# A change to a kernel

A Trainium2 kernel in raw Bass. Each change is traced through the code before it is run; then its result is given, and at the end why.

## The inputs

From the reference program:

~~~python
kernel_name = 'mk_macaron_d1_jaxref_r8_69a2a2'
_drawn_inputs = setup_inputs
def setup_inputs(seed: int=0):
    np.random.seed(seed)
    _w = jnp.asarray
    def _L0_attn_setup():
        import jax, jax.numpy as jnp
        import numpy as np
        COSINE_SIM_SCALE = 8.0
        LN_EPS = 1e-05
        HEADS = 8
        def _l2norm(t, eps=1e-12):
            return t * jax.lax.rsqrt(jnp.sum(t * t, axis=-1, keepdims=True) + eps)
        key = jax.random.key(seed)
        k1, k2, k3 = jax.random.split(key, 3)
        b, n, dim = (2, 256, 128)
        inner = 64
        return {'x': jax.random.normal(k1, (b, n, dim), dtype=jnp.float32), 'ln_w': jnp.ones((dim,), dtype=jnp.float32), 'ln_b': jnp.zeros((dim,), dtype=jnp.float32), 'w_qkv': jax.random.normal(k2, (dim, 3 * inner), dtype=jnp.float32) * 0.02, 'w_out': jax.random.normal(k3, (inner, dim), dtype=jnp.float32) * 0.02}
    _L0_attn_in = _L0_attn_setup()
    def _L0_ffn_setup():
        import jax, jax.numpy as jnp
        import numpy as np
        TEMPERATURE = 0.5
        CAPACITY_FACTOR = 1.25
        TOP_K = 1
        key = jax.random.key(seed)
        ks = jax.random.split(key, 5)
        B, S, D, H, E = (4, 256, 128, 256, 8)
        s = 0.02
        return {'x': jax.random.normal(ks[0], (B, S, D), jnp.float32), 'gate_w': jax.random.normal(ks[1], (E, D), jnp.float32) * s, 'gate_b': jnp.zeros((E,), jnp.float32), 'rms_w': jnp.ones((E,), jnp.float32), 'w1': jax.random.normal(ks[2], (E, D, H), jnp.float32) * s, 'b1': jnp.zeros((E, H), jnp.float32), 'w2': jax.random.normal(ks[3], (E, H, D), jnp.float32) * s, 'b2': jnp.zeros((E, D), jnp.float32)}
    _L0_ffn_in = _L0_ffn_setup()
    _d = {'L0_attn_x': _L0_attn_in['x'], 'L0_attn_ln_w': _L0_attn_in['ln_w'], 'L0_attn_ln_b': _L0_attn_in['ln_b'], 'L0_attn_w_qkv': _L0_attn_in['w_qkv'], 'L0_attn_w_out': _L0_attn_in['w_out'], 'L0_ffn_gate_w': _L0_ffn_in['gate_w'], 'L0_ffn_gate_b': _L0_ffn_in['gate_b'], 'L0_ffn_rms_w': _L0_ffn_in['rms_w'], 'L0_ffn_w1': _L0_ffn_in['w1'], 'L0_ffn_b1': _L0_ffn_in['b1'], 'L0_ffn_w2': _L0_ffn_in['w2'], 'L0_ffn_b2': _L0_ffn_in['b2']}
    _x0 = _d['L0_attn_x']
    _d['L0_attn_x'] = jax.random.normal(jax.random.fold_in(jax.random.key(seed), 1), (2, 1024, 128), dtype=_x0.dtype)
    del _x0
    return _d
def setup_inputs(seed=0):
    import zlib
    import numpy as np
    out = dict(_drawn_inputs(seed))
    spreads = {'L0_attn_ln_w': (1.0, 0.6),
     'L0_attn_ln_b': (0.0, 0.8),
     'L0_ffn_gate_b': (0.0, 0.8),
     'L0_ffn_rms_w': (1.0, 0.6),
     'L0_ffn_b1': (0.0, 0.1),
     'L0_ffn_b2': (0.0, 0.1)}
    factors = {'L0_attn_w_qkv': 4.813, 'L0_attn_w_out': 4.617, 'L0_ffn_gate_w': 8.0}
    for name, (base, spread) in spreads.items():
        noise = np.random.default_rng([zlib.crc32(name.encode()), seed]).standard_normal(out[name].shape)
        drawn = base * np.exp(spread * noise) if base else spread * noise
        out[name] = jnp.asarray(drawn.astype(out[name].dtype))
    for name, factor in factors.items():
        out[name] = (out[name] * factor).astype(out[name].dtype)
    return out
~~~

## The kernel

This version passes the check below. Parts that the changes do not touch are left out, as marked.

~~~python
from contextlib import ExitStack
import concourse.bass as bass
import numpy as np
from concourse import mybir
from concourse.alu_op_type import AluOpType as ALU
P = 128
BATCH, SEQ, DIM = 2, 1024, 128
TOKENS = BATCH * SEQ
TILES = TOKENS // P
GROUP_TILES = 4
GROUP = GROUP_TILES * P
GROUPS = TOKENS // GROUP
EXPERTS, HIDDEN = 8, 256
CHUNKS = EXPERTS * HIDDEN // P
WEIGHT_PARTS = 4
PART = CHUNKS * P // WEIGHT_PARTS
WARM_UP = 12
LAG = 3
RING = 4
VECTOR_ROUNDS = ((1, 2, 5, 7, 11, 13, 15), (1, 3, 6, 7, 12, 13, 15))
# ... lines 21 to 28 left out
S_SETS = 3
P_SLOTS = 8
PV_LAG = 3
FFN, ATT = 0, 1
Q_GROUPS = SEQ // GROUP
# ... lines 34 to 37 left out
          qk_copy=1, qk_sums=0, qk_guesses=1, qk_high=9, qk_transpose=12, q_copy=11, k_copy=12)
AT_LAST = dict(AT, ln_aggregate=5, ln_copy=7, residual=(0, 0), gate_product=5, gate_shift=10, att_stats=(3, 6),
               att_normalise=(8, 9), att_transpose=12, att_copy=12, att_qkv=13, qk_copy=3, qk_guesses=2,
               qk_high=10, q_copy=12, first_scores=12)
AT_FIRST = dict(AT, gate_product=8, gate_logits=8, gate_shift=12, gate_tanh=13, gate_weight=14)
# ... lines 43 to 48 stand in the diff
def score_items(q_group):
    full = [[(kt, 0, GROUP, 0)] for kt in range(GROUP_TILES * q_group)]
    d = GROUP_TILES * q_group
    diagonal = [[(d, 0, 512, 0)], [(d + 1, 128, 384, 0), (d + 3, 384, 128, 384)], [(d + 2, 256, 256, 0)]]
    return full + diagonal
def build(nc, x, ln_w, ln_b, w_qkv, w_out, gate_w, gate_b, rms_w, w1, b1, w2, b2, out):
# ... lines 55 to 58 left out
    x_d = x.rearrange("b (t p) d -> p (b t) d", p=P)
    out_d = out.rearrange("b (t p) d -> p (b t) d", p=P)
    ctx = ExitStack()
    with ctx:
        def sb(name, shape, dt=f32):
            return ctx.enter_context(nc.sbuf_tensor(name, shape, dt))
        def sem(name):
            return ctx.enter_context(nc.semaphore(name))
        x_sb = sb("x_sb", [P, TILES, DIM])
        xT_hi = sb("xT_hi", [P, TOKENS], f32r)
        xT_lo = sb("xT_lo", [P, TOKENS], f32r)
        xf = sb("xf", [P, 2, GROUP])
        w_raw = sb("w_raw", [P, 2 * CHUNKS * P])
        w1_raw, w2_raw = w_raw[:, 0:CHUNKS * P], w_raw[:, CHUNKS * P:2 * CHUNKS * P]
        w1_hi = sb("w1_hi", [P, CHUNKS * P], f32r)
        w1_lo = sb("w1_lo", [P, CHUNKS * P], f32r)
        w2_hi = sb("w2_hi", [P, CHUNKS * P], f32r)
        w2_lo = sb("w2_lo", [P, CHUNKS * P], f32r)
        h = sb("h", [P, RING, GROUP])
        h_hi = sb("h_hi", [P, RING, GROUP], f32r)
        h_lo = sb("h_lo", [P, RING, GROUP], f32r)
        yT = sb("yT", [P, GROUP])
# ... lines 81 to 87 left out
        ident = sb("ident", [P, P])
        ident16 = sb("ident16", [P, P], f16)
        ones = sb("ones", [P, P])
# ... lines 91 to 97 left out
        xn = sb("xn", [P, 2, GROUP_TILES, DIM])
# ... lines 99 to 118 left out
        probs = sb("probs", [P, P_SLOTS, 2, GROUP])
        oT = sb("oT", [P, GROUP])
        rden = sb("rden", [P, GROUP_TILES, 4])
        o_tok = sb("o_tok", [P, GROUP_TILES, INNER])
        o_feat = sb("o_feat", [INNER, GROUP])
        ps = ctx.enter_context(nc.psum_tensor("ps", [P, 8, GROUP], f32))
        x_in = [sem(f"x_in{g}") for g in range(GROUPS)]
        small_in, b2_in, rows_in, wqkv_in, wout_in = (sem(n) for n in ("small_in", "b2_in", "rows_in", "wqkv_in", "wout_in"))
        w1_in = [sem(f"w1_in{k}") for k in range(WEIGHT_PARTS)]
        w2_in = [sem(f"w2_in{k}") for k in range(WEIGHT_PARTS)]
# ... lines 129 to 134 stand in the diff
            [sem(f"{n}_{kind}") for kind in ("ffn", "att")]
            for n in ("bn_done", "mv_done", "var_done", "rstd_done", "xn_done", "ln_t", "xf_done"))
        hi_done, xT_ready = sem("hi_done"), sem("xT_ready")
        gate_mm, gate_logits_done, gate_self, gate_rms_done, gate_shifted, gate_tanh_done, gate_ready = (
            sem(n) for n in ("gate_mm", "gate_logits_done", "gate_self", "gate_rms_done", "gate_shifted", "gate_tanh_done",
                             "gate_ready"))
        up_done, gelu_done, h_hi_done, split_done, down_done = (
            sem(n) for n in ("up_done", "gelu_done", "h_hi_done", "split_done", "down_done"))
        y_evac, y_t, resid = sem("y_evac"), sem("y_t"), sem("resid")
        qkv_mm, qkv_copied, sq_done, seed_done, newton_done, qkn_done, hi16_done, stack_done, stack_t, qT_done, kT_done = (
            sem(n) for n in ("qkv_mm", "qkv_copied", "sq_done", "seed_done", "newton_done", "qkn_done", "hi16_done",
                             "stack_done", "stack_t", "qT_done", "kT_done"))
        scores_done, exp_done, mask_done, pv_done = (sem(n) for n in ("scores_done", "exp_done", "mask_done", "pv_done"))
        v_zero = sem("v_zero")
        o_copied, rden_done = sem("o_copied"), sem("rden_done")
        job_filled, job_emptied = sem("job_filled"), sem("job_emptied")
        units = [(b, qg, quad) for b in range(BATCH) for qg in range(Q_GROUPS) for quad in range(QUADS)]
        steps = []
        for u, (b, qg, quad) in enumerate(units):
            items = score_items(qg)
            for k, item in enumerate(items):
                for pair in range(2):
                    steps.append(dict(unit=u, b=b, qg=qg, quad=quad, pair=pair, item=item, first=(k == 0),
                                      last=(k == len(items) - 1), local=k,
                                      diagonal=any(kt >= GROUP_TILES * qg for kt, *_ in item)))
# ... lines 160 to 164 left out
        quads_until_unit = [max(i for i, st in enumerate(steps) if st["unit"] == u) // 2 + 1 for u in range(len(units))]
        last_quad = [n - 1 for n in quads_until_unit]
        halves = ((0, 1), (2, 3))
# ... lines 168 to 189 left out
        def vector_rounds(layer, c):
            return c in VECTOR_ROUNDS[layer]
        def rounded_until(layer, F, c):
            first, second = (len(chunks) for chunks in VECTOR_ROUNDS)
            here = sum(i <= c for i in VECTOR_ROUNDS[layer])
            return first * F + here if layer == 0 else second * F + (first - second) * GROUPS + here
# ... lines 196 to 206 left out
        def qkv_banks(p):
            return (BANK_LN, BANK_QT) if p == LAST - 1 else (BANK_QT, BANK_KT)
# ... lines 209 to 223 left out
        def low_features(eng, g):
            part = ds(g * GROUP, GROUP)
            eng.tensor_tensor(xT_lo[:, part], xf[:, FFN, :], xT_hi[:, part].bitcast(f32), ALU.subtract).then_inc(xT_ready, 1)
# ... lines 227 to 245 left out
        def low_parts(eng, p):
            eng.wait_ge(hi16_done, 2 * p + 2)
            for stack, which, at in ((q_stack, 0, 2 * HEAD_DIM), (k_stack, 1, HEAD_DIM)):
                eng.tensor_tensor(stack[:, :, at:at + HEAD_DIM], qkn[:, which, :, :], stack[:, :, 0:HEAD_DIM],
                                  ALU.subtract).then_inc(stack_done, 1)
        block = ctx.enter_context(nc.Block())
        @block.sync
# ... lines 253 to 259 stand in the diff
            def load_w2(k):
                sp.dma_start(w2_raw[:, PART * k:PART * k + PART].rearrange("p (c d) -> p c d", c=4),
                             w2_v[:, 4 * k:4 * k + 4, :]).then_inc(w2_in[k], 16)
            load_w1(0)
            sp.dma_start(small[0:CHUNKS, :], b1.rearrange("e (c p) -> (e c) p", p=P)).then_inc(small_in, 16)
            sp.dma_start(small[CHUNKS:CHUNKS + 1, :], ln_w.unsqueeze(0)).then_inc(small_in, 16)
            sp.dma_start(small[CHUNKS + 1:CHUNKS + 2, :], ln_b.unsqueeze(0)).then_inc(small_in, 16)
            sp.dma_start(small[CHUNKS + 2:SMALL, :], gate_w).then_inc(small_in, 16)
            sp.dma_start(b2_sb[:, :], b2).then_inc(b2_in, 16)
# ... lines 269 to 272 left out
            sp.dma_start(gate_b_row[:, :], gate_b.partition_broadcast(P)).then_inc(rows_in, 16)
            sp.dma_start(rms_w_row[:, :], rms_w.partition_broadcast(P)).then_inc(rows_in, 16)
# ... lines 275 to 277 left out
            for g in range(1, GROUPS):
                sp.dma_start(x_sb[:, 4 * g:4 * g + 4, :], x_d[:, 4 * g:4 * g + 4, :]).then_inc(x_in[g], 16)
            sp.dma_start(wqkv_sb[:, :], w_qkv).then_inc(wqkv_in, 16)
            sp.dma_start(wout_sb[:, :], w_out).then_inc(wout_in, 16)
            for g in range(GROUPS):
                for tiles in (halves if g == LAST else (range(GROUP_TILES),)):
                    t0, t1 = 4 * g + tiles[0], 4 * g + tiles[-1] + 1
                    sp.wait_ge(resid, GROUP_TILES * GROUPS + t1)
                    sp.dma_start(out_d[:, t0:t1, :], x_sb[:, t0:t1, :]).then_inc(out_stored, 16)
            sp.wait_ge(out_stored, 16 * (GROUPS + 1))
        @block.tensor
        def _(pe):
            def ln_transpose(kind, n, others):
                at_start = isinstance(n, int) and n == 0 and kind == FFN
                if not at_start:
                    pe.wait_ge(xn_done[kind], GROUP_TILES * n + GROUP_TILES)
                pe.wait_ge(xf_done[kind], n)
                pe.wait_ge(xf_done[1 - kind], others)
# ... lines 296 to 302 stand in the diff
                pe.wait_ge(gate_logits_done, F)
                for i in range(GROUP_TILES):
# ... lines 305 to 329 stand in the diff
                    pe.wait_ge(xf_done[FFN], ln_groups)
                    if att_groups:
                        pe.wait_ge(xf_done[ATT], att_groups)
                else:
                    pe.wait_ge(qkv_copied, LAST)
                for i in range(GROUP_TILES):
                    m = pe.transpose(ps[:, bank, P * i:P * i + P], yT[:, P * i:P * i + P], ident[:, :])
                m.then_inc(y_t, 1)
            def ffn_group(layer, g):
                F = GROUPS * layer + g
                last = isinstance(g, int) and g == LAST
                first = isinstance(g, int) and g == 0
                operands = layer == 0
# ... lines 343 to 361 stand in the diff
                        fill(len(jobs) - 4 + c // 2)
                    if c == at["gate_product"]:
                        if operands and g >= 3:
                            pe.wait_ge(kT_done, g - 2)
                        if operands and g >= 2:
                            pe.wait_ge(qkv_copied, g - 1)
                        if layer == 1 and first:
                            pe.wait_ge(job_emptied, len(jobs))
                        gate_product(F)
                    if operands and last and c == at["first_scores"]:
                        pe.wait_ge(qT_done, 1)
                        pe.wait_ge(kT_done, 1)
                        pe.wait_ge(gelu_done, CHUNKS * GROUPS - 2)
                        scores(0)
                    if c == at["ln_transpose"] and not last:
                        if layer or not first:
                            pe.wait_ge(resid, GROUP_TILES * F)
                        ln_transpose(FFN, F + 1, max(g - 1, 0) if layer == 0 else LAST)
# ... lines 380 to 386 left out
            def qkv_products(p):
                if p == 0:
                    pe.wait_ge(wqkv_in, 16)
                pe.wait_ge(xf_done[ATT], p + 1)
# ... lines 391 to 396 left out
                for i in range(GROUP_TILES):
                    m = pe.matmul(ps[:, qkv_banks(p)[i // 2], 192 * (i % 2):192 * (i % 2) + 192], xf[:, ATT, P * i:P * i + P],
                                  wqkv_sb[:, :], start=True, stop=True)
                m.then_inc(qkv_mm, 1)
            def transpose_stack(stack, bank):
                dst = ps[:, bank, :].bitcast(f16)
                for quad in range(QUADS):
                    for i in range(GROUP_TILES):
                        src = stack[:, HEADS * i + 4 * quad:HEADS * i + 4 * quad + 4, :].rearrange("p h r -> p (h r)")
                        m = pe.transpose(dst[:, GROUP * quad + P * i:GROUP * quad + P * i + P], src, ident16[:, :])
# ... lines 407 to 428 left out
            def pv(k):
                s = 2 * k
                st = steps[s]
                bank = output_bank(st["unit"])
                if st["first"] and st["unit"] == 0:
                    pe.wait_ge(kT_done, LAST - 1)
                if st["first"] and st["unit"] == 1:
                    pe.wait_ge(resid, GROUP_TILES * GROUPS)
                if st["first"] and st["unit"] > 1:
                    pe.wait_ge(job_emptied, sum(at < k for at, *_ in jobs))
# ... lines 439 to 442 left out
                for n, (kt, q0, width, at) in enumerate(st["item"]):
                    for j in range(4):
                        m = pe.matmul(ps[ROW * j:ROW * j + ROW, bank, q0:q0 + width],
                                      v_ones[:, SEQ // P * st["b"] + kt, 4 * st["quad"] + j, :],
                                      probs[:, (s + j // 2) % P_SLOTS, j % 2, at:at + width],
                                      start=(st["first"] and n == 0), stop=(st["last"] and n == len(st["item"]) - 1))
                m.then_inc(pv_done, 1)
            def fill(n):
                _, kind, arg = jobs[n]
                bank = ps[:, job_bank(n), :]
                if n:
                    pe.wait_ge(job_emptied, n)
                tiles = [slice(P * i, P * i + P) for i in range(GROUP_TILES)]
# ... lines 456 to 458 left out
                elif kind in ("ln", "ffn_ln"):
                    norm = ATT if kind == "ln" else FFN
                    pe.wait_ge(xn_done[norm], GROUP_TILES * (LAST + 1 if kind == "ln" else GROUPS + 1))
                    for i, tile in enumerate(tiles):
                        m = pe.transpose(bank[:, tile], xn[:, norm, i, :], ident[:, :])
                elif kind == "qk":
                    for tile in tiles:
                        m = pe.matmul(bank[:, tile], xf[:, ATT, tile], wqkv_sb[:, 0:2 * INNER], start=True, stop=True)
                elif kind == "v":
                    for i, tile in enumerate(tiles):
                        m = pe.matmul(bank[:, INNER * i:INNER * i + INNER], xf[:, ATT, tile],
                                      wqkv_sb[:, 2 * INNER:3 * INNER], start=True, stop=True)
                elif kind == "rows":
                    pe.wait_ge(o_copied, arg + 1)
                    for tile in tiles:
                        m = pe.transpose(bank[:, tile], oT[:, tile], ident[:, :])
                elif kind == "features":
                    for i, tile in enumerate(tiles):
                        m = pe.transpose(bank[0:INNER, tile], o_tok[:, i, :], ident[:, :])
                elif kind == "project":
# ... lines 479 to 498 stand in the diff
            next_job = 0
            for k in range(quad_steps + PV_LAG):
                if k < quad_steps:
                    st = steps[2 * k]
                    if st["first"]:
# ... lines 504 to 508 left out
                    for s in (2 * k, 2 * k + 1):
                        if s == 0:
                            continue
                        if s < S_SETS:
                            if s == 1:
                                pe.wait_ge(gelu_done, CHUNKS * GROUPS)
                            else:
                                pe.wait_ge(qkv_copied, LAST)
                                pe.wait_ge(y_evac, GROUPS)
                                pe.wait_ge(xf_done[FFN], GROUPS)
                        scores(s)
                    if k == 0:
# ... lines 521 to 530 stand in the diff
                        next_job += 1
            ffn_groups(nc.tensor, 1, lambda g: ffn_group(1, g))
            for half, bank in enumerate((BANK_YT, BANK_YT_LAST)):
                pe.wait_ge(y_evac, 2 * GROUPS + half)
                if half == 0:
                    pe.wait_ge(xf_done[FFN], 2 * GROUPS)
                for i in halves[half]:
                    m = pe.transpose(ps[:, bank, P * i:P * i + P], yT[:, P * i:P * i + P], ident[:, :])
                m.then_inc(y_t, 1)
        @block.scalar
        def _(act):
            def ffn_features(layer, F, g):
                act.wait_ge(ln_t[FFN], F + 1 - layer)
                act.wait_ge(xT_ready, F)
                act.wait_ge(gate_mm, F)
                nc.scalar.activation(xf[:, FFN, :], ps[:, BANK_LN, :], ACT.Copy).then_inc(xf_done[FFN], 1)
                act.wait_ge(xf_done[FFN], F + 1)
                nc.scalar.activation(xT_hi[:, ds(g * GROUP, GROUP)], xf[:, FFN, :], ACT.Copy).then_inc(hi_done, 1)
            def affine_features(p):
                act.wait_ge(ln_t[ATT], p + 1)
                act.wait_ge(qkv_mm, p)
                nc.scalar.activation(xf[:, ATT, :], ps[:, BANK_LN, :], ACT.Identity, bias=cols[:, COL_LNB:COL_LNB + 1],
                                     scale=cols[:, COL_LNW:COL_LNW + 1]).then_inc(xf_done[ATT], 1)
            def qkv_halves(p):
                return [(half, ps[:, qkv_banks(p)[half], 0:384].rearrange("p (t c) -> p t c", t=2)) for half in range(2)]
            def square_qk(p):
                act.wait_ge(qkv_mm, p + 1)
                act.wait_ge(seed_done, SEED_OPS * p)
                for half, qkv in qkv_halves(p):
                    nc.scalar.activation(sq[:, 2 * half:2 * half + 2, :], qkv[:, :, 0:2 * INNER], ACT.Square).then_inc(sq_done, 1)
            def copy_qkv(p):
                act.wait_ge(qkn_done, 2 * p)
                for half, qkv in qkv_halves(p):
                    nc.scalar.activation(qk_raw[:, 2 * half:2 * half + 2, :], qkv[:, :, 0:2 * INNER], ACT.Copy)
# ... lines 565 to 567 left out
                for half, qkv in qkv_halves(p):
                    last = nc.scalar.activation(v_ones[:, 4 * p + 2 * half:4 * p + 2 * half + 2, :, 0:HEAD_DIM],
                                                qkv[:, :, 2 * INNER:3 * INNER].rearrange("p t (h d) -> p t h d", h=HEADS),
                                                ACT.Copy)
                last.then_inc(qkv_copied, 1)
            def copy_k(p):
                act.wait_ge(stack_t, p + 1)
                nc.scalar.activation(kT[:, :, GROUP * p:GROUP * p + GROUP],
                                     ps[:, BANK_KT, :].bitcast(f16).rearrange("p (a q) -> p a q", a=QUADS),
                                     ACT.Copy).then_inc(kT_done, 1)
            def high_stacks(p):
# ... lines 579 to 581 left out
                for dst, which in high_parts():
                    nc.scalar.activation(dst, twice(which), ACT.Copy).then_inc(hi16_done, 1)
# ... lines 584 to 586 left out
            def gelu(layer, F, c):
                n = CHUNKS * F + c
                act.wait_ge(up_done, n + 1)
                slot = c % RING
                bias = cols[:, COL_B1 + c:COL_B1 + c + 1]
                if not (isinstance(n, int) and n < RING):
                    act.wait_ge(split_done, n - RING + 1)
                    act.wait_ge(down_done, n - RING + 1)
                first = nc.scalar.activation(h[:, slot, :], ps[:, BANK_H + slot, :], ACT.Gelu, bias=bias)
                if not vector_rounds(layer, c):
                    nc.scalar.activation(h_hi[:, slot, :], ps[:, BANK_H + slot, :], ACT.Gelu, bias=bias).then_inc(gelu_done, 1)
                else:
                    first.then_inc(gelu_done, 1)
            def exp_scores(s):
# ... lines 601 to 604 left out
                bank = 2 * (s % S_SETS)
                nc.scalar.activation(probs[:, s % P_SLOTS, :, 0:width], ps[:, bank:bank + 2, 0:width], ACT.Exp,
                                     scale=SCALE).then_inc(exp_done, 1)
            def evacuate_y(F):
                act.wait_ge(down_done, CHUNKS * F + CHUNKS)
                if not (isinstance(F, int) and F == 0):
                    act.wait_ge(y_t, F)
                at_end = isinstance(F, int) and F == 2 * GROUPS - 1
                width = GROUP // 2 if at_end else GROUP
                for q0 in range(0, GROUP, width):
                    nc.scalar.activation(yT[:, q0:q0 + width], ps[:, BANK_Y, q0:q0 + width], ACT.Identity,
                                         bias=cols[:, COL_B2:COL_B2 + 1]).then_inc(y_evac, 1)
            def ffn_group(layer, g):
                F = GROUPS * layer + g
                last = isinstance(g, int) and g == GROUPS - 1
                first = isinstance(g, int) and g == 0
                operands = layer == 0
                at = schedule(layer, first, last)
                for c in range(CHUNKS):
                    if layer == 0 and first and c in (0, 2):
                        weight_hi(2 + c // 2)
                    if operands and last and c == CHUNKS - LAG + 1:
                        nc.scalar.activation(table_use[:, 1:2], ones[:, 0:1], ACT.Exp)
                    if operands and c == CHUNKS - 1 and last:
# ... lines 629 to 631 left out
                    if c == CHUNKS - 1:
                        evacuate_y(F)
                    if c + LAG < CHUNKS:
                        gelu(layer, F, c + LAG)
                    elif not last:
                        gelu(layer, F + 1, c + LAG - CHUNKS)
# ... lines 638 to 651 left out
                        gate_tanh_of(F)
            def weight_hi(k):
                part = slice(PART * k, PART * k + PART)
                act.wait_ge(w2_in[k], 16)
                nc.scalar.activation(w2_hi[:, part], w2_raw[:, part], ACT.Copy).then_inc(w2_hi_ready, 1)
# ... lines 657 to 670 stand in the diff
            for c in range(LAG):
                gelu(1, GROUPS, c)
            ffn_groups(nc.scalar, 1, lambda g: ffn_group(1, g))
        @block.vector
        def _(dve):
            def x_tile(g, i):
                return x_sb[:, ds(4 * g + i, 1), :].rearrange("p a d -> p (a d)")
            def stats(kind, g, tiles):
                for i in tiles:
                    dve.bn_stats(bn_part[:, kind, i, :], x_tile(g, i)).then_inc(bn_done[kind], 1)
# ... lines 681 to 688 stand in the diff
                dve.wait_ge(ln_t[kind], n - jobs_before)
                for i in tiles:
                    dve.tensor_scalar(xn[:, kind, i, :], x_tile(g, i), mean_var[:, kind, i, 0:1], rstd[:, kind, i:i + 1],
                                      ALU.subtract, ALU.mult).then_inc(xn_done[kind], 1)
            def per_tile(v):
# ... lines 694 to 696 left out
            def gate_logits(F):
                dve.wait_ge(gate_mm, F + 1)
                dve.tensor_tensor(logits[:, :, :], ps[:, BANK_GATE, 0:GROUP_TILES * EXPERTS].rearrange("p (t e) -> p t e", e=EXPERTS),
# ... lines 700 to 706 left out
            def gate_shift(F):
# ... lines 708 to 714 left out
                dve.tensor_tensor(gate_tmp[:, :, :], logits[:, :, :], per_tile(gate_max[:, :]), ALU.subtract).then_inc(gate_shifted, 1)
# ... lines 716 to 726 left out
            def split(layer, F, c):
                n = CHUNKS * F + c
                slot = c % RING
                dve.wait_ge(gelu_done, n + 1)
                if not (isinstance(n, int) and n < RING):
                    dve.wait_ge(down_done, n - RING + 1)
                if vector_rounds(layer, c):
                    dve.tensor_copy(h_hi[:, slot, :], h[:, slot, :]).then_inc(h_hi_done, 1)
                    dve.wait_ge(h_hi_done, rounded_until(layer, F, c))
                dve.tensor_tensor(h_lo[:, slot, :], h[:, slot, :], h_hi[:, slot, :].bitcast(f32),
                                  ALU.subtract).then_inc(split_done, 1)
            def residual(F, g, tiles=range(GROUP_TILES), bank=BANK_YT, transposed=1):
                dve.wait_ge(y_t, F + transposed)
                dve.wait_ge(gate_ready, 5 * F + 5)
                for i in tiles:
                    xi = x_tile(g, i)
                    dve.scalar_tensor_tensor(xi, ps[:, bank, P * i:P * i + P], gate_half[:, i:i + 1], xi,
# ... lines 744 to 774 left out
            def copy_q(p):
                dve.wait_ge(stack_t, p + 1)
                dve.tensor_copy(qT[:, :, GROUP * p:GROUP * p + GROUP],
                                ps[:, BANK_QT, :].bitcast(f16).rearrange("p (a q) -> p a q", a=QUADS)).then_inc(qT_done, 1)
            def ffn_group(layer, g):
                F = GROUPS * layer + g
                last = isinstance(g, int) and g == LAST
                first = isinstance(g, int) and g == 0
                operands = layer == 0
                at = schedule(layer, first, last)
                for c in range(CHUNKS):
                    if c == at["ln_aggregate"] and not last:
                        wait_stats(FFN, F + 1)
                    if c + LAG < CHUNKS:
# ... lines 789 to 795 stand in the diff
                            if layer == 0:
                                dve.wait_ge(x_in[g + 1], 16)
                            stats(FFN, g + 1, halves[0])
                        if c == at["ln_stats"][1]:
                            stats(FFN, g + 1, halves[1])
                        if c == at["ln_aggregate"]:
                            aggregate(FFN)
                        for half in range(2):
                            if c == at["ln_normalise"][half]:
                                normalise(FFN, F + 1, g + 1, halves[half], jobs_before=layer)
                    for half in range(2):
                        if c == at["residual"][half] and not first:
                            residual(F - 1, g - 1, halves[half])
                    if operands and g >= 1:
                        for half in range(2):
                            if c == at["att_stats"][half]:
                                stats(ATT, g - 1, halves[half])
                        if c == at["att_aggregate"]:
                            wait_stats(ATT, g - 1)
                            aggregate(ATT)
                        for half in range(2):
                            if c == at["att_normalise"][half]:
                                normalise(ATT, g - 1, g - 1, halves[half])
# ... lines 819 to 825 left out
                    if operands and last and c == CHUNKS - 1:
                        square_sums(g - 1)
                        guesses(g - 1)
                    if layer == 1 and first:
# ... lines 830 to 839 left out
                    if c == at["gate_shift"]:
                        gate_shift(F)
                    if c == at["gate_weight"]:
                        gate_weight(F)
            def first_stats(F):
# ... lines 845 to 850 stand in the diff
                dve.tensor_copy(w1_hi[:, part], w1_raw[:, part]).then_inc(w1_hi_ready, 1)
                dve.wait_ge(w1_hi_ready, k + 1)
                dve.tensor_tensor(w1_lo[:, part], w1_raw[:, part], w1_hi[:, part].bitcast(f32),
                                  ALU.subtract).then_inc(w1_ready, 1)
            def copy_o(u):
# ... lines 856 to 858 left out
                dve.tensor_copy(oT[:, :], ps[:, output_bank(u), :]).then_inc(o_copied, 1)
            def empty(n):
                _, kind, arg = jobs[n]
                bank = ps[:, job_bank(n), :]
                dve.wait_ge(job_filled, n + 1)
                if kind == "q_stack":
                    dve.tensor_copy(qT[:, :, GROUP * arg:GROUP * arg + GROUP],
                                    bank.bitcast(f16).rearrange("p (a q) -> p a q", a=QUADS)).then_inc(job_emptied, 1)
                elif kind == "k_stack":
                    dve.tensor_copy(kT[:, :, GROUP * arg:GROUP * arg + GROUP], bank.bitcast(f16).rearrange("p (a q) -> p a q", a=QUADS)).then_inc(job_emptied, 1)
                elif kind == "ln":
                    dve.wait_ge(qkv_mm, LAST)
                    dve.tensor_scalar(xf[:, ATT, :], bank, cols[:, COL_LNW:COL_LNW + 1], cols[:, COL_LNB:COL_LNB + 1],
                                      ALU.mult, ALU.add).then_inc(job_emptied, 1)
                elif kind == "qk":
                    dve.wait_ge(qkn_done, 2 * arg)
                    dve.tensor_copy(qk_raw[:, :, :].rearrange("p t c -> p (t c)"), bank).then_inc(job_emptied, 1)
                elif kind == "v":
                    dve.tensor_copy(v_ones[:, 4 * arg:4 * arg + 4, :, 0:HEAD_DIM],
                                    bank[:, 0:GROUP_TILES * INNER].rearrange("p (t h d) -> p t h d", t=GROUP_TILES, h=HEADS)
                                    ).then_inc(job_emptied, 1)
                elif kind == "ffn_ln":
                    dve.wait_ge(gate_mm, GROUPS)
                    dve.tensor_copy(xf[:, FFN, :], bank).then_inc(xf_done[FFN], 1)
                    dve.wait_ge(xf_done[FFN], GROUPS + 1)
                    dve.tensor_copy(xT_hi[:, 0:GROUP], bank).then_inc(job_emptied, 1)
                elif kind == "rows":
                    quad = units[arg][2]
                    rows = bank.rearrange("p (t h r) -> p t h r", t=GROUP_TILES, h=4)
# ... lines 888 to 892 left out
                                      ALU.mult).then_inc(job_emptied, 1)
                elif kind == "features":
                    dve.tensor_copy(o_feat[:, :], bank[0:INNER, :]).then_inc(job_emptied, 1)
                elif kind == "project":
                    t0 = SEQ // P * units[arg][0] + GROUP_TILES * units[arg][1]
# ... lines 898 to 916 stand in the diff
            stats(ATT, LAST, range(GROUP_TILES))
            wait_stats(ATT, LAST)
            aggregate(ATT)
            inverse_lengths(dve, LAST - 1)
            unit_vectors(dve, LAST - 1)
            stacks(LAST - 1)
            for n, (_, kind, arg) in enumerate(jobs[:-3]):
                if kind == "ffn_ln":
                    normalise(FFN, GROUPS, 0)
# ... lines 926 to 937 left out
                if (kind, arg) == ("project", 1):
                    dve.wait_ge(job_emptied, n + 1)
                    first_stats(GROUPS)
# ... lines 941 to 944 left out
            for c in range(LAG):
                split(1, GROUPS, c)
            ffn_groups(nc.vector, 1, lambda g: ffn_group(1, g))
            residual(2 * GROUPS - 1, LAST, halves[0])
            residual(2 * GROUPS - 1, LAST, halves[1], BANK_YT_LAST, transposed=2)
        @block.gpsimd
        def _(pool):
# ... lines 952 to 956 left out
            def ln_once(n):
                pool.wait_ge(mv_done[FFN], GROUP_TILES * n + GROUP_TILES)
                add_eps(FFN, mean_var[:, FFN, :, 1])
                pool.wait_ge(var_done[FFN], n + 1)
                pool.wait_ge(xn_done[FFN], GROUP_TILES * n)
                power(rstd[:, FFN, :], var_eps[:, FFN, :]).then_inc(rstd_done[FFN], 1)
            def ln_twice(n):
# ... lines 964 to 967 left out
                pool.wait_ge(xn_done[ATT], GROUP_TILES * n)
# ... lines 969 to 972 left out
            def ffn_group(layer, g):
                F = GROUPS * layer + g
                last = isinstance(g, int) and g == LAST
# ... lines 976 to 986 left out
                if not last:
                    pool.wait_ge(hi_done, F + 2 - layer)
                    low_features(pool, g + 1)
            pool.memset(ones[:, :], 1.0).then_inc(const_self, 1)
# ... lines 991 to 993 left out
            pool.affine_select(ident[:, :], ones[:, :], [[1, P]], ALU.is_equal, 0.0, base=0,
                               channel_multiplier=-1).then_inc(const_ready, 1)
            pool.memset(stack_words(q_stack), 0.0).then_inc(const_self, 1)
            pool.memset(stack_words(k_stack), 0.0).then_inc(const_self, 1)
            pool.memset(v_ones[:, :, :, HEAD_DIM:HEAD_DIM + 1].rearrange("p t h r -> p (t h) r"), 1.0).then_inc(const_self, 1)
            pool.memset(v_ones[:, TILES // 2:TILES, :, HEAD_DIM + 1:ROW].rearrange("p t h r -> p (t h) r"), 0.0).then_inc(const_self, 1)
            ln_once(0)
# ... lines 1001 to 1006 stand in the diff
            pool.wait_ge(const_ready, 1)
            pool.tensor_copy(ident16[:, :], ident[:, :]).then_inc(const_ready, 1)
            for g in range(1, GROUPS):
                ffn_group(0, g)
            for s, st in enumerate(steps):
# ... lines 1012 to 1014 left out
                for _, _, _, at in st["item"]:
# ... lines 1016 to 1037 left out
~~~

## The check

Each version is built for the chip and then run in the instruction-level simulator with its race detector on. The run must end, and the outputs must be finite and agree with the reference within bounds. A version can fail by a data race, a semaphore race, a deadlock, NaN or inf, wrong values, a read of memory that it has not written, or a refusal by the build. The simulator fills memory that was never written with NaN and refuses most reads of bytes that still belong to an earlier tile. The race detector takes semaphore waits and drains, with what follows from them, as order. Queue order serves between TensorE's matmuls and transposes, except in the row-tile case below; on another engine it does not order a compute instruction's write after an earlier compute instruction's read, whatever the distance. It also counts as data races, when nothing orders them, two engines on one PSUM bank and 32-partition quadrant, reads included; two matmuls from different row tiles of one tiling mode into one bank and quadrant; and two Pool instructions in which different Q7 cores both read or both write the same 16 partitions, the cores being counted from each operand's start partition. A wait on an engine's compute instruction covers its earlier compute instructions. Most reads of SBUF or PSUM bytes last written under another tensor's name are refused, padding included.

## Change 1, to the kernel above

~~~diff
--- before.py
+++ after.py
@@ -43,6 +43,7 @@
 BANK_H, BANK_Y, BANK_LN, BANK_YT, BANK_GATE = 0, 4, 5, 5, 7
 BANK_YT_LAST = 6
 BANK_QT, BANK_KT = 6, 7
+FIRST_BANKS = BANK_LN, BANK_QT
 COL_B1, COL_LNW, COL_LNB, COL_GATE = 0, CHUNKS, CHUNKS + 1, CHUNKS + 2
 SMALL = CHUNKS + 2 + EXPERTS
 COL_B2 = SMALL
@@ -129,6 +130,8 @@
         out_stored = sem("out_stored")
         const_self, const_ready = sem("const_self"), sem("const_ready")
         small_t, cols_ready = sem("small_t"), sem("cols_ready")
+        first_half_t, first_half_hi = sem("first_half_t"), sem("first_half_hi")
+        x_in_first = sem("x_in_first")
         w1_hi_ready, w1_ready = sem("w1_hi_ready"), sem("w1_ready")
         w2_hi_ready, w2_ready = sem("w2_hi_ready"), sem("w2_ready")
         bn_done, mv_done, var_done, rstd_done, xn_done, ln_t, xf_done = (
@@ -253,7 +256,8 @@
         def _(sp):
             w1_v = w1.rearrange("e d h -> d e h")
             w2_v = w2.rearrange("e (c p) d -> p (e c) d", p=P)
-            sp.dma_start(x_sb[:, 0:4, :], x_d[:, 0:4, :]).then_inc(x_in[0], 16)
+            sp.dma_start(x_sb[:, 0:2, :], x_d[:, 0:2, :]).then_inc(x_in_first, 16)
+            sp.dma_start(x_sb[:, 2:4, :], x_d[:, 2:4, :]).then_inc(x_in[0], 16)
             def load_w1(k):
                 sp.dma_start(w1_raw[:, PART * k:PART * k + PART].rearrange("d (e h) -> d e h", e=2),
                              w1_v[:, 2 * k:2 * k + 2, :]).then_inc(w1_in[k], 16)
@@ -296,7 +300,10 @@
                 for i in range(GROUP_TILES):
                     if at_start:
                         pe.wait_ge(xn_done[kind], i + 1)
-                    m = pe.transpose(ps[:, BANK_LN, P * i:P * i + P], xn[:, kind, i, :], ident[:, :])
+                    bank = FIRST_BANKS[i // 2] if at_start else BANK_LN
+                    m = pe.transpose(ps[:, bank, P * i:P * i + P], xn[:, kind, i, :], ident[:, :])
+                    if at_start and i == 1:
+                        m.then_inc(first_half_t, 1)
                 m.then_inc(ln_t[kind], 1)
             def gate_product(F):
                 pe.wait_ge(xf_done[FFN], F + 1)
@@ -305,25 +312,44 @@
                     m = pe.matmul(ps[:, BANK_GATE, EXPERTS * i:EXPERTS * i + EXPERTS], xf[:, FFN, P * i:P * i + P],
                                   cols[:, COL_GATE:COL_GATE + EXPERTS], start=True, stop=True)
                 m.then_inc(gate_mm, 1)
-            def up(F, c, g):
+            def up(layer, F, c, g):
                 n = CHUNKS * F + c
                 if not (isinstance(n, int) and n < RING):
                     pe.wait_ge(gelu_done, n - RING + 1)
                 bank = ps[:, BANK_H + c % RING, :]
                 w = slice(P * c, P * c + P)
                 cols_g = ds(g * GROUP, GROUP)
+                starts = isinstance(n, int) and n < CHUNKS and c % 4 == 0
+                if c == 0:
+                    if layer == 1 and isinstance(g, int) and g == 0:
+                        pe.wait_ge(xT_ready, F + 1)
+                    else:
+                        pe.wait_ge(hi_done, F + 1 - layer)
+                if starts:
+                    pe.wait_ge(w1_hi_ready, c // 4 + 1)
                 pe.matmul(bank, w1_hi[:, w], xT_hi[:, cols_g], start=True, stop=False)
-                pe.matmul(bank, w1_hi[:, w], xT_lo[:, cols_g], start=False, stop=False)
-                pe.matmul(bank, w1_lo[:, w], xT_hi[:, cols_g], start=False, stop=True).then_inc(up_done, 1)
-            def down(F, c):
-                pe.wait_ge(split_done, CHUNKS * F + c + 1)
-                if isinstance(F, int) and F == 0 and c % 4 == 0:
-                    pe.wait_ge(w2_ready, c // 4 + 1)
+                if starts:
+                    pe.wait_ge(w1_ready, c // 4 + 1)
+                pe.matmul(bank, w1_lo[:, w], xT_hi[:, cols_g], start=False, stop=False)
+                if c == 0:
+                    pe.wait_ge(xT_ready, F + 1)
+                pe.matmul(bank, w1_hi[:, w], xT_lo[:, cols_g], start=False, stop=True).then_inc(up_done, 1)
+            def down(layer, F, c):
+                starts = isinstance(F, int) and F == 0 and c % 4 == 0
                 w = slice(P * c, P * c + P)
                 y = ps[:, BANK_Y, :]
+                if vector_rounds(layer, c):
+                    pe.wait_ge(h_hi_done, rounded_until(layer, F, c))
+                else:
+                    pe.wait_ge(gelu_done, CHUNKS * F + c + 1)
+                if starts:
+                    pe.wait_ge(w2_hi_ready, c // 4 + 1)
                 pe.matmul(y, w2_hi[:, w], h_hi[:, c % RING, :], start=(c == 0), stop=False)
-                pe.matmul(y, w2_hi[:, w], h_lo[:, c % RING, :], start=False, stop=False)
-                pe.matmul(y, w2_lo[:, w], h_hi[:, c % RING, :], start=False, stop=(c == CHUNKS - 1)).then_inc(down_done, 1)
+                if starts:
+                    pe.wait_ge(w2_ready, c // 4 + 1)
+                pe.matmul(y, w2_lo[:, w], h_hi[:, c % RING, :], start=False, stop=False)
+                pe.wait_ge(split_done, CHUNKS * F + c + 1)
+                pe.matmul(y, w2_hi[:, w], h_lo[:, c % RING, :], start=False, stop=(c == CHUNKS - 1)).then_inc(down_done, 1)
             def y_transposes(F, bank=BANK_YT, ln_groups=GROUPS, att_groups=LAST):
                 pe.wait_ge(y_evac, F + 1)
                 if bank == BANK_LN:
@@ -343,19 +369,15 @@
                 at = schedule(layer, first, last)
                 for c in range(CHUNKS):
                     if c:
-                        down(F, c)
+                        down(layer, F, c)
                     if c + LAG < CHUNKS:
-                        if layer == 0 and g == 0 and (c + LAG) % 4 == 0:
-                            pe.wait_ge(w1_ready, (c + LAG) // 4 + 1)
-                        up(F, c + LAG, g)
+                        up(layer, F, c + LAG, g)
                     elif not last:
-                        if c + LAG == CHUNKS:
-                            pe.wait_ge(xT_ready, F + 2)
-                        up(F + 1, c + LAG - CHUNKS, g + 1)
+                        up(layer, F + 1, c + LAG - CHUNKS, g + 1)
                     if c == 0:
                         if layer or not first:
                             pe.wait_ge(y_evac, F)
-                        down(F, 0)
+                        down(layer, F, 0)
                         if not first:
                             y_transposes(F - 1, ln_groups=F + 1, att_groups=g - 1 if operands else LAST)
                     if layer == 1 and first and c in (2, 4, 6):
@@ -479,20 +501,22 @@
                     for tile in tiles:
                         m = pe.matmul(bank[:, tile], o_feat[:, tile], wout_sb[:, :], start=True, stop=True)
                 m.then_inc(job_filled, 1)
+            def keep_busy(times):
+                for _ in range(times):
+                    pe.matmul(ps[:, BANK_H + RING - 1, 0:P], ones[:, :], ones[:, :], start=True, stop=True)
             pe.wait_ge(const_self, 1)
-            for _ in range(WARM_UP):
-                pe.matmul(ps[:, BANK_H + RING - 1, 0:P], ones[:, :], ones[:, :], start=True, stop=True)
+            keep_busy(WARM_UP)
             pe.wait_ge(const_ready, 1)
             pe.wait_ge(small_in, 64)
             pe.transpose(ps[:, BANK_GATE, 0:SMALL], small[:, :], ident[0:SMALL, 0:SMALL])
             pe.wait_ge(b2_in, 16)
             pe.matmul(ps[:, BANK_GATE, COL_B2:COL_B2 + 1], b2_sb[:, :], ones[0:EXPERTS, 0:1],
                       start=True, stop=True).then_inc(small_t, 1)
+            keep_busy(2)
             ln_transpose(FFN, 0, 0)
-            pe.wait_ge(xT_ready, 1)
-            pe.wait_ge(w1_ready, 1)
+            keep_busy(2)
             for c in range(LAG):
-                up(0, c, 0)
+                up(0, 0, c, 0)
             ffn_groups(nc.tensor, 0, lambda g: ffn_group(0, g))
             pe.wait_ge(qT_done, 2)
             pe.wait_ge(wout_in, 16)
@@ -521,10 +545,9 @@
                         y_transposes(LAST, BANK_YT_LAST)
                 if k >= PV_LAG:
                     if k == quad_steps + PV_LAG - 1:
-                        pe.wait_ge(xT_ready, GROUPS + 1)
                         for c in range(LAG):
                             pe.wait_ge(exp_done, len(steps) - 2 + c // 2 + 1)
-                            up(GROUPS, c, 0)
+                            up(1, GROUPS, c, 0)
                     pv(k - PV_LAG)
                     if jobs[next_job][0] == k - PV_LAG:
                         fill(next_job)
@@ -657,14 +680,20 @@
             act.wait_ge(const_self, 3)
             nc.scalar.activation(table_use[:, 0:1], ones[:, 0:1], ACT.Gelu)
             weight_hi(0)
+            act.wait_ge(first_half_t, 1)
+            nc.scalar.activation(xT_hi[:, 0:GROUP // 2], ps[:, BANK_LN, 0:GROUP // 2], ACT.Copy).then_inc(first_half_hi, 1)
             act.wait_ge(ln_t[FFN], 1)
-            nc.scalar.activation(xT_hi[:, 0:GROUP], ps[:, BANK_LN, :], ACT.Copy).then_inc(hi_done, 1)
+            nc.scalar.activation(xT_hi[:, GROUP // 2:GROUP], ps[:, FIRST_BANKS[1], GROUP // 2:GROUP], ACT.Copy).then_inc(hi_done, 1)
+            act.wait_ge(cols_ready, 1)
+            gelu(0, 0, 0)
             act.wait_ge(xT_ready, 1)
-            nc.scalar.activation(xf[:, FFN, :], ps[:, BANK_LN, :], ACT.Copy).then_inc(xf_done[FFN], 1)
+            for half in range(2):
+                part = slice(GROUP // 2 * half, GROUP // 2 * half + GROUP // 2)
+                copied = nc.scalar.activation(xf[:, FFN, part], ps[:, FIRST_BANKS[half], part], ACT.Copy)
+            copied.then_inc(xf_done[FFN], 1)
+            gelu(0, 0, 1)
             weight_hi(1)
-            act.wait_ge(cols_ready, 1)
-            for c in range(LAG):
-                gelu(0, 0, c)
+            gelu(0, 0, 2)
             ffn_groups(nc.scalar, 0, lambda g: ffn_group(0, g))
             for s in range(1, len(steps)):
                 exp_scores(s)
@@ -681,8 +710,8 @@
             def wait_stats(kind, n):
                 dve.wait_ge(bn_done[kind], GROUP_TILES * n + GROUP_TILES)
                 dve.wait_ge(rstd_done[kind], n)
-            def aggregate(kind):
-                for i in range(GROUP_TILES):
+            def aggregate(kind, tiles=range(GROUP_TILES)):
+                for i in tiles:
                     dve.bn_aggr(mean_var[:, kind, i, :], bn_part[:, kind, i, :]).then_inc(mv_done[kind], 1)
             def normalise(kind, n, g, tiles=range(GROUP_TILES), jobs_before=0):
                 dve.wait_ge(rstd_done[kind], n + 1)
@@ -789,7 +818,7 @@
                         split(layer, F, c + LAG)
                     elif not last:
                         split(layer, F + 1, c + LAG - CHUNKS)
-                    if layer == 0 and first and c == 0:
+                    if layer == 0 and first and c == 2:
                         weight_parts(3)
                     if not last:
                         if c == at["ln_stats"][0]:
@@ -845,6 +874,12 @@
                 stats(FFN, 0, range(GROUP_TILES))
                 wait_stats(FFN, F)
                 aggregate(FFN)
+            def first_halves():
+                for half, landed in enumerate((x_in_first, x_in[0])):
+                    dve.wait_ge(landed, 16)
+                    stats(FFN, 0, halves[half])
+                    dve.wait_ge(bn_done[FFN], 2 * half + 2)
+                    aggregate(FFN, halves[half])
             def weight_parts(k):
                 part = slice(PART * k, PART * k + PART)
                 dve.wait_ge(w1_in[k], 16)
@@ -898,19 +933,21 @@
                     xi = x_sb[:, t0:t0 + GROUP_TILES, :].rearrange("p t d -> p (t d)")
                     dve.tensor_tensor(xi, bank, xi, ALU.add).then_inc(job_emptied, 1)
             dve.memset(v_ones[:, 0:TILES // 2, :, HEAD_DIM + 1:ROW].rearrange("p t h r -> p (t h) r"), 0.0).then_inc(v_zero, 1)
-            dve.wait_ge(x_in[0], 16)
-            first_stats(0)
+            first_halves()
             weight_parts(0)
             normalise(FFN, 0, 0)
             dve.wait_ge(small_t, 1)
             dve.tensor_copy(cols[:, :], ps[:, BANK_GATE, 0:SMALL + 1]).then_inc(cols_ready, 1)
-            dve.wait_ge(hi_done, 1)
-            dve.tensor_tensor(xT_lo[:, 0:GROUP], ps[:, BANK_LN, :], xT_hi[:, 0:GROUP].bitcast(f32),
-                              ALU.subtract).then_inc(xT_ready, 1)
+            for half, rounded in enumerate((first_half_hi, hi_done)):
+                part = slice(GROUP // 2 * half, GROUP // 2 * half + GROUP // 2)
+                dve.wait_ge(rounded, 1)
+                low = dve.tensor_tensor(xT_lo[:, part], ps[:, FIRST_BANKS[half], part], xT_hi[:, part].bitcast(f32), ALU.subtract)
+            low.then_inc(xT_ready, 1)
             weight_parts(1)
+            split(0, 0, 0)
+            split(0, 0, 1)
             weight_parts(2)
-            for c in range(LAG):
-                split(0, 0, c)
+            split(0, 0, 2)
             ffn_groups(nc.vector, 0, lambda g: ffn_group(0, g))
             residual(LAST, LAST, bank=BANK_YT_LAST)
             dve.wait_ge(resid, GROUP_TILES * GROUPS)
@@ -1001,6 +1038,8 @@
             for k in range(4):
                 part = slice(PART * k, PART * k + PART)
                 pool.wait_ge(w2_hi_ready, k + 1)
+                if k == 0:
+                    pool.wait_ge(xn_done[FFN], GROUP_TILES)
                 pool.tensor_tensor(w2_lo[:, part], w2_raw[:, part], w2_hi[:, part].bitcast(f32),
                                    ALU.subtract).then_inc(w2_ready, 1)
             ffn_group(0, 0)
~~~

### Trace

1. Inventory of the diff, in order.
   - `FIRST_BANKS = BANK_LN, BANK_QT`, that is banks 5 and 6.
   - New semaphores `first_half_t`, `first_half_hi`, `x_in_first`.
   - The first x load becomes two DMAs: tiles 0–1 on `x_in_first`, tiles 2–3 on `x_in[0]`.
   - `ln_transpose` at the start writes tiles 0,1 to bank 5 and tiles 2,3 to bank 6.
   - `up` and `down` take `layer`, reorder their three matmuls and wait per operand. Callers drop their `w1_ready`/`xT_ready` waits.
   - `keep_busy` issues extra matmuls into bank 3.
   - ScalarE start: half rounding, an early `gelu(0,0,0)`, `xf` copied in halves.
   - VectorE start: `aggregate` takes tiles, `first_halves`, halved `xT_lo`, splits between weight parts, `weight_parts(3)` at c == 2.
   - Pool waits `xn_done[FFN]` 4 before its first `w2_lo`.

2. x load and statistics. `first_halves` waits `x_in_first` 16, issues `bn_stats` for tiles 0,1, waits `bn_done` 2 and aggregates. It then waits `x_in[0]` 16, issues tiles 2,3, waits `bn_done` 4 and aggregates. Each DMA has its own semaphore, so 16 means that its data landed. `mv_done[FFN]` reaches 4, the value `ln_once(0)` waits for. The dropped `rstd_done >= 0` was empty. Later VectorE reads of these x tiles follow both waits.

3. First transposes. i = 0,1 write bank 5 columns 0–255, and `m.then_inc(first_half_t, 1)` rides on i = 1. i = 2,3 write bank 6 columns 256–511, and `ln_t` rides on i = 3. ScalarE reads `ps[:, BANK_LN, 0:GROUP // 2]` after `first_half_t` while TensorE writes bank 6. Does that collide? The Trainium skill's PSUM page makes a collision a matter of bank and quadrant, and these banks differ. The second ScalarE read takes `FIRST_BANKS[1]`, columns 256–511, after `ln_t`: the columns that were written.

4. VectorE and ScalarE on banks 5 and 6. VectorE reads bank 5 only after `first_half_hi` 1, when ScalarE's bank-5 read is complete; ScalarE may then be in bank 6. VectorE reads bank 6 after `hi_done` 1. ScalarE returns to both banks for `xf` only after `act.wait_ge(xT_ready, 1)`, whose increment sits on the second `low` and covers the first. No two engines share a bank at any point. Each subtract has one PSUM input and one SBUF input, which is legal.

5. Next writers of those banks. Bank 5: the next `ln_transpose` waits `xf_done` for its kind or the other's, and `xf_done[FFN]` 1 follows both `xf` copies. Bank 6: `qkv_products(0)` needs `xf_done[ATT]` 1 from `affine_features`, later on ScalarE than the `xf` copies. VectorE's read of bank 6 precedes `xT_ready` 1, which TensorE awaits in the first `up`. Both orders are carried by waits.

6. `up`, first trip. n = 0: waits `hi_done` 1, which covers the earlier half write on ScalarE, and `w1_hi_ready` 1, then multiplies `w1_hi` by `xT_hi`. It waits `w1_ready` 1 before `w1_lo`, and `xT_ready` 1 before `xT_lo`. c = 1,2,3 use the same weight part, since PART = 512 columns is four chunks. c = 4, 8, 12 wait for 2, 3, 4. The start flag is on the first matmul, the stop flag and `up_done` on the last.

7. `hi_done` in later groups. Layer 0 needs F+1: group 0 gives 1 and each `ffn_features` adds 1, so 4 after the layer. Group 4 is rounded by VectorE in the `ffn_ln` job without `hi_done`. Is 5 then reached for F = 4? `up(1, GROUPS, c, 0)` takes the branch `pe.wait_ge(xT_ready, F + 1)`, value 5, the same value as the removed wait. F = 5 needs `hi_done` 5, which is F+1−1. Pool's `hi_done, F + 2 - layer` for the following group gives the same count. With a loop-variable g the `isinstance` tests are false and the sums remain expressions.

8. `down`. Chunk 0 is not in `VECTOR_ROUNDS[0]`, so it waits `gelu_done` 1, which sits on the activation that writes `h_hi`. Chunk 1 is, so it waits `h_hi_done` 1. Chunk 7 of F = 1 needs 7 + 4 = 11: seven from F = 0, then 1, 2, 5, 7. Layer 1 also has seven rounds per group, so the formula runs on. `w2_hi_ready` guards `w2_hi`, `w2_ready` guards `w2_lo`, and `split_done` n+1 guards `h_lo`. `down_done` is on the last matmul, so ring slots are released only after all three reads.

9. `keep_busy`. Bank 3 is written by 128-row matmuls of `ones`, which `const_self` 1 covers. Its first reader is gelu of chunk 3, after `up(3)` overwrites with start=True; queue order serves between these TensorE writes. The small K=26 and K=8 matmuls are in bank 7, and their operands start at partition 0 like those of `keep_busy`, so at the start no two different row tiles meet in bank 3.

10. Can the new start order deadlock?
    - TensorE's first `up` needs VectorE's `weight_parts(0)` and both `low` operations; those need ScalarE's two roundings, which need only the transposes and `w2_in[0]`.
    - ScalarE's `gelu(0,0,0)` needs `cols_ready`, which VectorE gives before `low`, and `up_done` 1.
    - `split` 0 and 1 need `gelu_done` 1 and 2. The second needs `up(1)` and the `xf` copies, neither of which needs a split.
    - `gelu(0,0,2)` needs `up_done` 3; TensorE issues all three ups before any down.
    - `down(0)` needs `w2_ready` 1. Pool's added wait for `xn_done` 4 needs `normalise`, whose `rstd_done` Pool gives earlier in `ln_once(0)`.
    - No cycle closes.

11. `weight_parts(3)` now at c == 2, after `split(5)`. `split(5)` needs `gelu_done` 6 and `down_done` 2. `up(5)` is issued at TensorE's c = 2, after `down(2)`, whose `split_done` 3 came before the loop. `up(12)`, the first user, comes at c = 9. `up(8)` at c = 5 uses part 2, done before the loop. `down(8)` and `down(12)` use `w2_hi` parts from ScalarE's c = 0 and 2. All are available in time.

12. Removed waits that guarded something else. VectorE's read of `small_t` data in bank 7 and its write of `cols` precede `xT_ready` 1, still awaited before `gate_product(0)`. The `exp_done` waits before layer 1's ups remain, so score banks are free. ScalarE rewrites `xT_hi` in layer 1 long after `up_done` was awaited by gelu. The part of the scalar loop that calls `ffn_features` is left out; its count rests on Pool's matching formula.

13. Weighing. The riskiest new access is the three engines' use of banks 5 and 6 in halves. `first_half_t`, `first_half_hi`, `hi_done` and `act.wait_ge(xT_ready, 1)` close it. Next is reading `h_hi` before the split, closed by the `gelu_done`/`h_hi_done` choice. No fault emerged, so the forecast is a pass.

Verdict before the run: it passes the check (chance of passing: 90 in 100).

### Result

The version passed the check. It also gave the right result on a Trainium2 chip.

## Why change 1 passed

A near version failed with a data race:

~~~text
PsumBankConflict: PSUM bank conflict (core 0): Activation READ(ps) and the earlier PE WRITE(ps) both use PSUM bank 5, partitions 0-31, and nothing orders them: the earlier instruction is PE instruction #20 and engine Activation is only synchronized with PE instructions through #18.
Prior Instruction I-116 :  PE Matmult wait:S[xn_done_ffn]>=4 out=[dt.float32@ps_set+2944:[[4096, 128], [1, 128]]] in=[dt.float32@ident_set:[[128, 128], [1, 128]], dt.float32@xn_set+384:[[1024, 128], [1, 128]]] start_tensor_calc=True stop_tensor_calc=True is_transpose=True tile_size=(128, 128) tile_position=(0, 0)  update:S[ln_t_ffn]++1
[cut]
~~~

From that version to this one:

~~~diff
--- before.py
+++ after.py
@@ -44,4 +44,5 @@
 BANK_YT_LAST = 6
 BANK_QT, BANK_KT = 6, 7
+FIRST_BANKS = BANK_LN, BANK_QT
 COL_B1, COL_LNW, COL_LNB, COL_GATE = 0, CHUNKS, CHUNKS + 1, CHUNKS + 2
 SMALL = CHUNKS + 2 + EXPERTS
@@ -300,5 +301,6 @@
                     if at_start:
                         pe.wait_ge(xn_done[kind], i + 1)
-                    m = pe.transpose(ps[:, BANK_LN, P * i:P * i + P], xn[:, kind, i, :], ident[:, :])
+                    bank = FIRST_BANKS[i // 2] if at_start else BANK_LN
+                    m = pe.transpose(ps[:, bank, P * i:P * i + P], xn[:, kind, i, :], ident[:, :])
                     if at_start and i == 1:
                         m.then_inc(first_half_t, 1)
@@ -682,8 +684,12 @@
             nc.scalar.activation(xT_hi[:, 0:GROUP // 2], ps[:, BANK_LN, 0:GROUP // 2], ACT.Copy).then_inc(first_half_hi, 1)
             act.wait_ge(ln_t[FFN], 1)
-            nc.scalar.activation(xT_hi[:, GROUP // 2:GROUP], ps[:, BANK_LN, GROUP // 2:GROUP], ACT.Copy).then_inc(hi_done, 1)
+            nc.scalar.activation(xT_hi[:, GROUP // 2:GROUP], ps[:, FIRST_BANKS[1], GROUP // 2:GROUP], ACT.Copy).then_inc(hi_done, 1)
             act.wait_ge(cols_ready, 1)
             gelu(0, 0, 0)
-            nc.scalar.activation(xf[:, FFN, :], ps[:, BANK_LN, :], ACT.Copy).then_inc(xf_done[FFN], 1)
+            act.wait_ge(xT_ready, 1)
+            for half in range(2):
+                part = slice(GROUP // 2 * half, GROUP // 2 * half + GROUP // 2)
+                copied = nc.scalar.activation(xf[:, FFN, part], ps[:, FIRST_BANKS[half], part], ACT.Copy)
+            copied.then_inc(xf_done[FFN], 1)
             gelu(0, 0, 1)
             weight_hi(1)
@@ -936,5 +942,5 @@
                 part = slice(GROUP // 2 * half, GROUP // 2 * half + GROUP // 2)
                 dve.wait_ge(rounded, 1)
-                low = dve.tensor_tensor(xT_lo[:, part], ps[:, BANK_LN, part], xT_hi[:, part].bitcast(f32), ALU.subtract)
+                low = dve.tensor_tensor(xT_lo[:, part], ps[:, FIRST_BANKS[half], part], xT_hi[:, part].bitcast(f32), ALU.subtract)
             low.then_inc(xT_ready, 1)
             weight_parts(1)
~~~

The change could most easily have broken where ScalarE starts rounding the first half while TensorE is still transposing tiles 2 and 3. `act.wait_ge(first_half_t, 1)` covers TensorE only through the transpose of i = 1. What keeps the rest apart is `bank = FIRST_BANKS[i // 2] if at_start else BANK_LN`: tiles 2 and 3 go to bank 6 while ScalarE reads bank 5.

The near version put all four tiles in bank 5. Its message names a ScalarE read of `ps` against PE instruction #20, the transpose waiting on `xn_done_ffn` >= 4 that increments `ln_t_ffn`, hence i = 3. Synchronization reached only #18, which is i = 1. The columns were disjoint, but the message and the PSUM page both count bank and quadrant. The ScalarE read is the `first_half_hi` activation: it is the only one between ScalarE's waits on `first_half_t` and `ln_t[FFN]`, and every later read of bank 5 follows the second wait.

The same hunks keep ScalarE and VectorE apart. VectorE reads bank 5 after `first_half_hi` and bank 6 after `hi_done`, and ScalarE's `xf` copies now wait for `act.wait_ge(xT_ready, 1)`. The near version lacked that wait.

The trace in hindsight. The forecast was right. Steps 3 and 4 decided it: the half transposes in banks 5 and 6, then the waits between ScalarE and VectorE on each bank. Step 13 names that as the riskiest access, and the near version's message confirms it. No step's conclusion is found false, but step 10's "only" leaves out `act.wait_ge(const_self, 3)` ahead of the two roundings; Pool's memsets before `ln_once(0)` meet it, so no cycle arises. Recounted: `rounded_until(0, 1, 7)` is 7 + 4 = 11; `hi_done` is 4 after layer 0, and F = 5 needs 5; `xT_ready` 5 serves F = 4. The result bears out the orders traced in steps 10 and 11. Step 12 rested partly on the left-out call of `ffn_features`, and said so.

To carry over. When a reader starts on half of a PSUM tile while TensorE still writes the other half, check that the halves lie in different banks, since disjoint columns of one bank and quadrant still conflict. Then check that every later reader and writer follows the new bank split.
